# A change to a kernel

A Trainium2 kernel in Tile for eight cores. Each change is traced through the code before it is run; then its result is given, and at the end why.

## The inputs

From the reference program:

~~~python
kernel_name = 'mk_xattn_ffn_d1_seqx_r4_7411a9'
~~~

The reference program's inputs, by name, type and shape, before any split over the cores:

~~~text
x: bfloat16 [2, 512, 256]
ctx_1024: bfloat16 [2, 1024, 256]
L0_xattn_cos: bfloat16 [1024, 32]
L0_xattn_sin: bfloat16 [1024, 32]
L0_xattn_ln_lat_g: bfloat16 [256]
L0_xattn_ln_lat_b: bfloat16 [256]
L0_xattn_ln_ctx_g: bfloat16 [256]
L0_xattn_ln_ctx_b: bfloat16 [256]
L0_xattn_Wq: bfloat16 [256, 1024]
L0_xattn_Wkv: bfloat16 [256, 2048]
L0_xattn_Wo: bfloat16 [1024, 256]
L0_xattn_bo: bfloat16 [256]
L0_ffn_wg: bfloat16 [256, 8]
L0_ffn_W: bfloat16 [8, 256, 256]
L0_ffn_b: bfloat16 [8, 256]
~~~

## The kernel

This version passes the check below.

~~~python
import numpy as np
import concourse.bass as bass
from concourse import mybir
from concourse.masks import make_identity
BF = mybir.dt.bfloat16
F32 = mybir.dt.float32
U32 = mybir.dt.uint32
AF = mybir.ActivationFunctionType
OP = mybir.AluOpType
ET = mybir.EngineType
HD = 64
D = 256
EPS = 1e-5
SHIFT = -60.0
E_HI = float(np.exp(np.float64(11.0 + SHIFT)))
E_LO = float(np.exp(np.float64(-11.0 + SHIFT)))
SCALE = 0.125
NE = 8
CAP = 128.0
GROUPS = [list(range(8))]
ALL = ("core_a", "core_b", "hbm")
def input_shard_spec():
    return {
        "x": ("core_a", ("core_b", "hbm"), None),
        "ctx_1024": ("core_a", ("core_b", "hbm"), None),
        "L0_xattn_Wq": (None, ALL),
    }
def kernel(tc, ins, outs):
    nc = tc.nc
    v, s, g, t, sy = nc.vector, nc.scalar, nc.gpsimd, nc.tensor, nc.sync
    out = outs[0]
    Wkv = ins["L0_xattn_Wkv"]
    with tc.sbuf_pool(name="c", bufs=1) as cp, tc.sbuf_pool(name="w", bufs=2) as wp, \
            tc.psum_pool(name="ps", bufs=1) as pp:
        def big(name):
            return pp.tile([128, 1024], F32, name=name, tag="big", bufs=2)
        def bigb(name):
            return pp.tile([128, 2048], BF, name=name, tag="big", bufs=2)
        def one(name, dt=F32):
            return pp.tile([128, 512 if dt == F32 else 1024], dt, name=name, tag="one", bufs=2)
        def onx(name, shape=(128, 512)):
            return pp.tile(list(shape), F32, name=name, tag="onx", bufs=2)
        x_sb = cp.tile([128, D], BF, name="x_sb")
        ctx_sb = cp.tile([128, 2, D], BF, name="ctx_sb")
        wk_sb = cp.tile([128, 2, 128], BF, name="wk_sb")
        wv_sb = cp.tile([128, 2, 128], BF, name="wv_sb")
        wq_sb = cp.tile([128, 2, 128], BF, name="wq_sb")
        cs_sb = cp.tile([128, 2, 4, 2, 32], BF, name="cs_sb")
        gbr = [cp.tile([4, 128], BF, name=f"gbr{i}") for i in range(2)]
        wo_sb = cp.tile([128, 8, D], BF, name="wo_sb")
        we_sb = [cp.tile([128, 4, 2, D], BF, name=f"we_sb{i}") for i in range(2)]
        weT = cp.tile([128, 2, NE * D], BF, name="weT")
        wg_sb = cp.tile([128, 2, NE], BF, name="wg_sb")
        bo_sb = cp.tile([128, D], BF, name="bo_sb")
        be_sb = cp.tile([NE, D], BF, name="be_sb")
        for i, nm in ((2, "L0_xattn_ln_ctx_g"), (3, "L0_xattn_ln_ctx_b"), (0, "L0_xattn_ln_lat_g"), (1, "L0_xattn_ln_lat_b")):
            j = 2 * (i % 2)
            g.dma_start(out=gbr[i // 2][j:j + 2, :], in_=ins[nm][:].rearrange("(k p) -> k p", p=128))
        pid = sy.partition_id()
        s.dma_start(out=ctx_sb[:], in_=ins["ctx_1024"][0, :, :].rearrange("(p t) d -> p t d", t=2))
        s.dma_start(out=x_sb[:], in_=ins["x"][0, :, :])
        for a, nm in enumerate(("L0_xattn_cos", "L0_xattn_sin")):
            s.dma_start(out=cs_sb[:, a], in_=ins[nm][:, :].rearrange("(g p t) c -> p g t c", g=4, t=2))
        s.preload_act_table_set("natural_log_exp_and_others")
        wkv_v = Wkv[:, :].rearrange("(k p) c -> p k c", p=128)
        sy.dma_start(out=wk_sb[:], in_=wkv_v[:, :, bass.ds(pid * 128, 128)])
        sy.dma_start(out=wq_sb[:], in_=ins["L0_xattn_Wq"][:, :].rearrange("(k p) c -> p k c", p=128))
        sy.dma_start(out=wv_sb[:], in_=wkv_v[:, :, bass.ds(pid * 128 + 1024, 128)])
        we_v = ins["L0_ffn_W"][:, :, :].rearrange("e (q p) h -> p e q h", p=128)
        for e in range(4):
            sy.dma_start(out=we_sb[0][:, e], in_=we_v[:, e])
        sy.dma_start(out=wg_sb[:], in_=ins["L0_ffn_wg"][:, :].rearrange("(k p) e -> p k e", p=128))
        sy.dma_start(out=bo_sb[:], in_=ins["L0_xattn_bo"][:].rearrange("(o d) -> o d", o=1).to_broadcast([128, D]))
        sy.dma_start(out=be_sb[:], in_=ins["L0_ffn_b"][:, :])
        def late_loads():
            sy.dma_start(out=wo_sb[:], in_=ins["L0_xattn_Wo"][:, :].rearrange("(k p) d -> p k d", p=128))
            sy.dma_start(out=we_sb[1][:], in_=we_v[:, 4:8])
        ident = cp.tile([128, 128], BF, name="ident")
        ones_row = cp.tile([1, 128], BF, name="ones_row")
        eps_c = cp.tile([128, 2], F32, name="eps_c")
        va = [cp.tile([128, 8, 2, HD + 1], BF, name=f"va{b}") for b in range(2)]
        zw = cp.tile([128, 512], BF, name="zw")
        wsw = cp.tile([128, 2, 2, HD], BF, name="wsw")
        csx = cp.tile([128, 2, 2, 4, 4, 32], BF, name="csx")
        cT = [cp.tile([128, 2, 512], BF, name=f"cT{i}") for i in range(2)]
        iota_e = cp.tile([128, NE], F32, name="iota_e")
        Lm = cp.tile([128, 128], BF, name="Lm")
        pmt = cp.tile([128, 16, 128], BF, name="pmt")
        pm = cp.tile([128, 8, 128], BF, name="pm")
        st = cp.tile([128, 3, 6], F32, name="st")
        mv = cp.tile([128, 3, 2], F32, name="mv")
        lnv = cp.tile([128, 3], F32, name="lnv")
        rs = cp.tile([128, 3], F32, name="rs")
        xn = cp.tile([128, 1, D], BF, name="xn")
        ctxn = cp.tile([128, 2, D], BF, name="ctxn")
        xTl = cp.tile([128, 2, 2, 64], BF, name="xTl")
        cTl = [cp.tile([128, 2, 128], BF, name=f"cTl{i}") for i in range(2)]
        xall = [cp.tile([128, 8, 2, 64], BF, name=f"xall{i}") for i in range(2)]
        call = [cp.tile([128, 8, 2, 128], BF, name=f"call{i}") for i in range(2)]
        gbf = [cp.tile([128, 4], F32, name=f"gbf{i}") for i in range(2)]
        qT0 = [cp.tile([128, 256], BF, name=f"qT0{n}") for n in range(2)]
        qT1 = cp.tile([128, 2, 256], BF, name="qT1")
        qT = [[qT0[0][:], qT0[1][:]], [qT1[:, 0], qT1[:, 1]]]
        kT = [[cp.tile([128, 512], BF, name=f"kT{b}{i}") for i in range(2)] for b in range(2)]
        on = [[cp.tile([128, 2, 2, HD], BF, name=f"on{b}{n}") for n in range(2)] for b in range(2)]
        ot = cp.tile([128, 8, 2, 64], BF, name="ot")
        rcv = cp.tile([128, 8, 2, 64], BF, name="rcv")
        oh_all = cp.tile([128, 8, NE], BF, name="oh_all")
        ohb = cp.tile([128, NE], BF, name="ohb")
        fin = cp.tile([128, D], BF, name="fin")
        fin_all = [cp.tile([32, 8, D], BF, name=f"fin_all{b}") for b in range(4)]
        def warm(ps, n):
            for _ in range(n):
                t.matmul(ps, zw[:, 0:128], zw[:], start=True, stop=True)
        def rstd(lo, hi, scale, col):
            s.activation(lnv[:, lo:hi], mv[:, lo:hi, 1], AF.Ln, scale=scale, bias=eps_c[:, col:col + 1])
            s.activation(rs[:, lo:hi], lnv[:, lo:hi], AF.Exp, scale=-0.5)
        def norm(dst, src, i):
            v.tensor_scalar(dst, src, mv[:, i, 0:1], rs[:, i:i + 1], op0=OP.subtract, op1=OP.mult)
        def aff(dst, src, gi, k):
            v.tensor_scalar(dst, src, gbf[gi][:, k:k + 1], gbf[gi][:, 2 + k:3 + k], op0=OP.mult, op1=OP.add)
        def load_gb(gi):
            gps = one("gps", BF)
            t.transpose(gps[:, 0:4], gbr[gi][:], ident[0:4, 0:4])
            v.tensor_copy(gbf[gi][:], gps[:, 0:4])
        def cs_build(eng, a, i):
            src = cs_sb[:, a, :, i].unsqueeze(2).to_broadcast([128, 4, 4, 32])
            if eng is s:
                s.copy(csx[:, i, a], src)
            else:
                eng.tensor_copy(csx[:, i, a], src)
        def cs_transp(i):
            cps = bigb("cps")
            for a in range(2):
                for j in range(4):
                    c = a * 512 + j * 128
                    t.transpose(cps[:, c:c + 128], csx[:, i, a, j].rearrange("p r c -> p (r c)"), ident[:])
            return cps
        def transp(tp, c0, src):
            for k in range(2):
                t.transpose(tp[:, c0 + k * 128:c0 + (k + 1) * 128], src[:, k * 128:(k + 1) * 128], ident[:])
        def we_transp(q, tp):
            for k in range(2):
                for e in range(2):
                    for fq in range(2):
                        c = k * 512 + e * 256 + fq * 128
                        ee = 2 * q + e
                        t.transpose(tp[:, c:c + 128], we_sb[ee // 4][:, ee % 4, fq, k * 128:(k + 1) * 128], ident[:])
        def we_evac(eng, q, tp):
            dst, src = weT[:, :, q * 512:(q + 1) * 512], tp[:, 0:1024].rearrange("p (k n) -> p k n", k=2)
            if eng is s:
                s.copy(dst, src)
            else:
                v.tensor_copy(dst, src)
        def mm_k(b, i, kk, g0):
            for w in range(2):
                for k in range(2):
                    lhs = wk_sb[:, k] if w == 0 else wsw[:, k].rearrange("p h c -> p (h c)")
                    t.matmul(kk[:, w * 256:(w + 1) * 256], lhs, call[i][:, b * 4 + g0:b * 4 + g0 + 2, k], start=k == 0, stop=k == 1)
        def ev_k(b, i, kk, eng, g0):
            sl = slice(g0 * 128, (g0 + 2) * 128)
            t1 = wp.tile([128, 2, 256], BF, name="kt1", bufs=2)
            v.tensor_tensor(t1[:], kk[:].rearrange("p (w n) -> p w n", w=2), cT[i][:, :, sl], op=OP.mult)
            eng.tensor_tensor(kT[b][i][:, sl], t1[:, 0], t1[:, 1], op=OP.add)
        def mm_q(b, n, dst):
            for k in range(2):
                t.matmul(dst, wq_sb[:, k], xall[n][:, b * 4:(b + 1) * 4, k], start=k == 0, stop=k == 1)
        def mm_v(b, i, vv):
            for gg in range(4):
                for k in range(2):
                    t.matmul(vv[:, gg * 128:(gg + 1) * 128], call[i][:, b * 4 + gg, k], wv_sb[:, k], start=k == 0, stop=k == 1)
        def ev_v(eng, b, i, vv):
            dst = va[b][:, i * 4:(i + 1) * 4, :, 0:HD]
            src = vv[:, 0:512].rearrange("p (g h c) -> p g h c", g=4, h=2)
            if eng is s:
                s.copy(dst, src)
            else:
                v.tensor_copy(dst, src)
        P = {}
        O = {}
        cnt = {}
        def qk(b, n, i, gp):
            ps = big("sps")
            for u in range(2):
                gg = gp * 2 + u
                for h in range(2):
                    c = h * 512 + u * 256
                    t.matmul(ps[:, c:c + 256], kT[b][i][h * 64:(h + 1) * 64, gg * 128:(gg + 1) * 128],
                             qT[b][n][h * 64:(h + 1) * 64], start=True, stop=True)
            p_sb = wp.tile([128, 2, 2, 256], BF, name="p_sb", bufs=10)
            s.activation(p_sb[:].rearrange("p h i n -> p (h i n)"), ps[:], AF.Exp, scale=SCALE, bias=SHIFT)
            P[b, n, i, gp] = p_sb
        def cl(key):
            v.tensor_scalar(P[key][:], P[key][:], E_HI, E_LO, op0=OP.min, op1=OP.max)
        def av(b, n, i, gp):
            if (b, n) not in O:
                O[b, n] = pp.tile([128, 4, HD + 1], F32, name="ops", tag="onx", bufs=2)
                cnt[b, n] = 0
            for h in range(2):
                for u in range(2):
                    for jj in range(2):
                        cnt[b, n] += 1
                        t.matmul(O[b, n][:, jj * 2 + h], P[b, n, i, gp][:, h, u, jj * 128:(jj + 1) * 128], va[b][:, i * 4 + gp * 2 + u, h],
                                 start=cnt[b, n] == 1, stop=cnt[b, n] == 32, skip_group_check=True)
        def fin_o(b, n):
            rz = wp.tile([128, 4, 1], F32, name="rz", bufs=2)
            v.reciprocal(rz[:], O[b, n][:, :, HD:HD + 1])
            v.tensor_tensor(on[b][n][:].rearrange("p j h d -> p (j h) d"), O[b, n][:, :, 0:HD], rz[:].to_broadcast([128, 4, HD]), op=OP.mult)
        def otr(b, n, tp):
            for jj in range(2):
                t.transpose(tp[:, jj * 128:(jj + 1) * 128], on[b][n][:, jj].rearrange("p h d -> p (h d)"), ident[:])
            v.tensor_copy(ot[:, b * 4:(b + 1) * 4, n], tp[:, 0:256].rearrange("p (s f) -> p s f", f=64))
        with tc.manual_schedule(engines={ET.PE, ET.Activation, ET.DVE, ET.Pool}):
            make_identity(nc, ident[:])
            v.memset(zw[:], 0.0)
            v.memset(ones_row[:], 1.0)
            v.memset(eps_c[:, 0:1], EPS)
            v.memset(eps_c[:, 1:2], EPS * EPS)
            for b in range(2):
                v.memset(va[b][:, :, :, HD:HD + 1], 1.0)
            shared = [xall[0][:], xall[1][:], call[0][:], call[1][:], rcv[:], oh_all[:], fin_all[0][:], fin_all[1][:], fin_all[2][:], fin_all[3][:]]
            with tc.collective(replica_groups=GROUPS, shared_outs=shared, sems=10) as cc:
                def bcast(i, dst, src):
                    cc.remote_dma_broadcast_einops(dst[:], src, remote_sem=cc.sems[i], repeat="R p k n -> S p R k n")
                    cc.wait_inc(cc.sems[i], 16, acquire=[dst[:]])
                def a2a():
                    cc.remote_dma_broadcast_einops(rcv[:], ot[:], remote_sem=cc.sems[3], rearrange="R p S n f -> S p R n f")
                    cc.wait_inc(cc.sems[3], 16, acquire=[rcv[:]])
                wu = big("wu")
                warm(wu[:, 0:512], 8)
                cs_build(g, 0, 0)
                cs_build(g, 1, 0)
                def ln_gather(i):
                    tpc = one("tpc", BF)
                    transp(tpc, 0, ctxn[:, i])
                    for k in range(2):
                        aff(cTl[i][:, k], tpc[:, k * 128:(k + 1) * 128], 1, k)
                v.bn_stats(st[:, 1], ctx_sb[:, 0])
                v.bn_aggr(mv[:, 1], st[:, 1])
                rstd(1, 2, 1.0, 0)
                v.bn_stats(st[:, 2], ctx_sb[:, 1])
                v.bn_stats(st[:, 0], x_sb[:])
                norm(ctxn[:, 0], ctx_sb[:, 0], 1)
                v.bn_aggr(mv[:, 0], st[:, 0])
                v.bn_aggr(mv[:, 2], st[:, 2])
                rstd(0, 1, 1.0 + EPS, 1)
                rstd(2, 3, 1.0, 0)
                load_gb(1)
                ln_gather(0)
                bcast(1, call[0], cTl[0][:])
                g.tensor_copy(wsw[:, :, :, 32:64], wk_sb[:].rearrange("p k (h c) -> p k h c", h=2)[:, :, :, 0:32])
                g.tensor_scalar(wsw[:, :, :, 0:32], wk_sb[:].rearrange("p k (h c) -> p k h c", h=2)[:, :, :, 32:64], -1.0, None, op0=OP.mult)
                cs_build(s, 0, 1)
                cs_build(s, 1, 1)
                warm(wu[:, 0:512], 1)
                load_gb(0)
                norm(xn[:, 0], x_sb[:], 0)
                cps0 = cs_transp(0)
                tpx = one("tpx", BF)
                transp(tpx, 0, xn[:, 0])
                norm(ctxn[:, 1], ctx_sb[:, 1], 2)
                for k in range(2):
                    aff(xTl[:, :, k], tpx[:, k * 128:(k + 1) * 128].rearrange("p (u n) -> p u n", u=2), 0, k)
                bcast(0, xall[0], xTl[:, 0])
                bcast(8, xall[1], xTl[:, 1])
                s.copy(cT[0][:], cps0[:, 0:1024].rearrange("p (a n) -> p a n", a=2))
                ln_gather(1)
                bcast(2, call[1], cTl[1][:])
                tp = one("wtp", BF)
                we_transp(0, tp)
                cps1 = cs_transp(1)
                s.copy(cT[1][:], cps1[:, 0:1024].rearrange("p (a n) -> p a n", a=2))
                we_evac(v, 0, tp)
                g.iota(iota_e[:], pattern=[[1, NE]], base=0, channel_multiplier=0, allow_small_or_imprecise_dtypes=True)
                g.memset(Lm[:], 1.0)
                g.affine_select(out=Lm[:], in_=Lm[:], compare_op=OP.is_ge, fill=0.0, base=-1,
                                pattern=[[1, 128]], channel_multiplier=-1)
                g.memset(pmt[:, 0:8], 1.0)
                g.memset(pmt[:, 8:16], 0.0)
                order = [(b, n, i, gp) for b in range(2) for i in range(2) for n in range(2) for gp in range(2)]
                L = len(order)
                ka = one("ka")
                mm_k(0, 0, ka, 0)
                ev_k(0, 0, ka, v, 0)
                kb = one("kb")
                mm_k(0, 0, kb, 2)
                qa = onx("qa")
                mm_q(0, 0, qa[:, 0:256])
                s.copy(qT[0][0], qa[:, 0:256])
                vv0 = one("vv")
                mm_v(0, 0, vv0)
                qk(*order[0])
                ev_k(0, 0, kb, v, 2)
                qc = onx("qc")
                mm_q(0, 1, qc[:, 0:256])
                v.tensor_copy(qT[0][1], qc[:, 0:256])
                qk(*order[1])
                ev_v(v, 0, 0, vv0)
                for c in range(2):
                    kk = one("kk")
                    mm_k(0, 1, kk, 2 * c)
                    qk(*order[2 + c])
                    ev_k(0, 1, kk, v, 2 * c)
                    cl(order[c])
                def f_v(b, i, eng):
                    vv = one("vv")
                    mm_v(b, i, vv)
                    return lambda: ev_v(eng, b, i, vv)
                def f_q():
                    qq = one("qq")
                    for n in range(2):
                        mm_q(1, n, qq[:, n * 256:(n + 1) * 256])
                    return lambda: s.copy(qT1[:].rearrange("p n c -> p (n c)"), qq[:, 0:512])
                def f_k(b, i, g0, eng):
                    kk = one("kk")
                    mm_k(b, i, kk, g0)
                    return lambda: ev_k(b, i, kk, eng, g0)
                def f_late():
                    v.memset(wo_sb[0:1, 0, 0:1], 0.0)
                    v.memset(we_sb[1][0:1, 0, 0, 0:1], 0.0)
                    late_loads()
                def f_we(q):
                    tp = one("wtp", BF)
                    we_transp(q, tp)
                    we_evac(s, q, tp)
                def f_we1():
                    tp = one("wtp", BF)
                    we_transp(1, tp)
                    return lambda: we_evac(v, 1, tp)
                def f_otr(b, n):
                    tp = one("otp", BF)
                    otr(b, n, tp)
                mid = {0: lambda: f_k(1, 0, 0, g), 1: f_q, 2: lambda: f_k(1, 0, 2, g), 3: lambda: f_v(0, 1, s),
                       4: lambda: f_k(1, 1, 0, g), 5: lambda: f_v(1, 0, s), 6: lambda: f_k(1, 1, 2, g)}
                for m in range(0, 8, 2):
                    for c in (m - 2, m - 1):
                        if c >= 0:
                            av(*order[c])
                    if m == 0:
                        f_late()
                    if m == 6:
                        fin_o(0, 0)
                    for c in (m, m + 1):
                        if c > 1:
                            cl(order[c])
                        if c in mid:
                            mid[c]()()
                    for c in (m + 4, m + 5):
                        qk(*order[c])
                av(*order[6])
                av(*order[7])
                cl(order[8])
                f_otr(0, 0)
                qk(*order[12])
                fin_o(0, 1)
                cl(order[9])
                av(*order[8])
                qk(*order[13])
                cl(order[10])
                f_otr(0, 1)
                g.tensor_copy(pm[:], pmt[:, bass.ds(8 - g.partition_id(), 8), :])
                av(*order[9])
                v11 = f_v(1, 1, v)
                qk(*order[14])
                cl(order[11])
                av(*order[10])
                v11()
                cl(order[12])
                av(*order[11])
                qk(*order[15])
                av(*order[12])
                cl(order[13])
                av(*order[13])
                cl(order[14])
                fin_o(1, 0)
                wt = {}
                wt[1] = one("wtp", BF)
                av(*order[14])
                we_transp(1, wt[1])
                cl(order[15])
                f_otr(1, 0)
                av(*order[15])
                x1 = onx("x1")
                for src in (x_sb, bo_sb):
                    for n in range(2):
                        sl = slice(n * 64, (n + 1) * 64)
                        t.matmul(x1[sl, 0:D], ident[:, sl], src[:], start=src is x_sb, stop=False, skip_group_check=True)
                we_evac(s, 1, wt[1])
                fin_o(1, 1)
                f_otr(1, 1)
                wt[2] = one("wtp", BF)
                we_transp(2, wt[2])
                we_evac(s, 2, wt[2])
                a2a()
                wt[3] = one("wtp", BF)
                we_transp(3, wt[3])
                we_evac(v, 3, wt[3])
                ys = [big("y0"), big("y1")]
                warm(ys[0][:, 0:512], 3)
                for r in range(8):
                    for n in range(2):
                        t.matmul(x1[n * 64:(n + 1) * 64, 0:D], rcv[:, r, n], wo_sb[:, r], start=False, stop=r == 7, skip_group_check=True)
                warm(ys[1][:, 0:512], 5)
                st2 = cp.tile([128, 6], F32, name="st2")
                mv2 = cp.tile([128, 2], F32, name="mv2")
                ln2 = cp.tile([128, 1], F32, name="ln2")
                rs2 = cp.tile([128, 1], F32, name="rs2")
                h_sb = cp.tile([128, D], BF, name="h_sb")
                x1s = cp.tile([128, D], F32, name="x1s")
                hT = cp.tile([128, 2, 128], BF, name="hT")
                ohT = cp.tile([NE, 128], BF, name="ohT")
                v.bn_stats(st2[:], x1[:, 0:D])
                v.bn_aggr(mv2[:], st2[:])
                s.activation(ln2[:], mv2[:, 1:2], AF.Ln, bias=eps_c[:, 0:1])
                s.activation(rs2[:], ln2[:], AF.Exp, scale=-0.5)
                v.tensor_scalar(h_sb[:], x1[:, 0:D], mv2[:, 0:1], None, op0=OP.subtract)
                s.copy(x1s[:], x1[:, 0:D])
                tp = one("htp", BF)
                for k in range(2):
                    t.transpose(tp[:, k * 128:(k + 1) * 128], h_sb[:, k * 128:(k + 1) * 128], ident[:])
                v.tensor_copy(hT[:].rearrange("p k n -> p (k n)"), tp[:, 0:256])
                ys += [one("y2"), onx("y3")]
                lg = onx("lg")
                for k in range(2):
                    t.matmul(lg[:, 0:NE], hT[:, k], wg_sb[:, k], start=k == 0, stop=k == 1)
                ysb = cp.tile([128, NE * D], BF, name="ysb")
                def expert(c):
                    for k in range(2):
                        t.matmul(ys[c][:, 0:512], hT[:, k], weT[:, k, c * 512:(c + 1) * 512], start=k == 0, stop=k == 1)
                def ysb_evac(eng, c):
                    dst, src = ysb[:, c * 512:(c + 1) * 512], ys[c][:, 0:512]
                    if eng is s:
                        s.copy(dst, src)
                    else:
                        v.tensor_copy(dst, src)
                m8 = cp.tile([128, 8], F32, name="m8")
                i8 = cp.tile([128, 8], U32, name="i8")
                nm = cp.tile([128, 1], F32, name="nm")
                esum = cp.tile([128, 1], F32, name="esum")
                ej = cp.tile([128, NE], F32, name="ej")
                gate = cp.tile([128, 1], F32, name="gate")
                ohf = cp.tile([128, NE], F32, name="ohf")
                ohg = cp.tile([128, NE], F32, name="ohg")
                kj = cp.tile([128, NE], F32, name="kj")
                kg = cp.tile([128, 1], F32, name="kg")
                krs = cp.tile([128, 1], F32, name="krs")
                xb = cp.tile([128, D], F32, name="xb")
                dg = cp.tile([128, NE, 128], BF, name="dg")
                expert(0)
                expert(1)
                v.max(m8[:], lg[:, 0:NE])
                v.max_index(i8[:], m8[:], lg[:, 0:NE])
                v.tensor_scalar(ohb[:], iota_e[:], i8[:, 0:1], None, op0=OP.is_equal)
                cc.remote_dma_broadcast_einops(oh_all[:], ohb[:], remote_sem=cc.sems[5], repeat="R p e -> S p R e")
                cc.wait_inc(cc.sems[5], 16, acquire=[oh_all[:]])
                v.tensor_scalar(ohf[:], iota_e[:], i8[:, 0:1], None, op0=OP.is_equal)
                v.tensor_scalar(nm[:], m8[:, 0:1], rs2[:], -1.0, op0=OP.mult, op1=OP.mult)
                for e in (6, 7):
                    g.tensor_scalar(dg[:, e], ident[:], ohf[:, e:e + 1], None, op0=OP.mult)
                ysb_evac(s, 0)
                s.activation(ej[:], lg[:, 0:NE], AF.Exp, bias=nm[:], scale=rs2[:], accum_out=esum[:])
                tpo = one("tpo", BF)
                t.transpose(tpo[0:NE, 0:128], ohb[:], ident[:])
                expert(2)
                expert(3)
                for e in range(6):
                    v.tensor_scalar(dg[:, e], ident[:], ohf[:, e:e + 1], None, op0=OP.mult)
                    if e == 2:
                        v.tensor_copy(ohT[:], tpo[0:NE, 0:128])
                ysb_evac(s, 1)
                ysb_evac(s, 2)
                v.reciprocal(gate[:], esum[:])
                v.tensor_scalar(ohg[:], ohf[:], gate[:], None, op0=OP.mult)
                ysb_evac(v, 3)
                yo = big("yo")
                lb = big("lb")
                t.matmul(lb[:, 0:NE], Lm[:], ohb[:], start=True, stop=False)
                for c in range(8):
                    t.matmul(lb[:, 0:NE], pm[:, c], oh_all[:, c], start=False, stop=c == 7)
                t.matmul(lb[:, 512:512 + D], ohT[:], be_sb[:], start=True, stop=True)
                for e in range(NE):
                    t.matmul(yo[:, 0:D], dg[:, e], ysb[:, e * D:(e + 1) * D], start=e == 0, stop=e == NE - 1)
                v.scalar_tensor_tensor(kj[:], lb[:, 0:NE], CAP, ohg[:], op0=OP.is_lt, op1=OP.mult, accum_out=kg[:])
                v.tensor_scalar(krs[:], kg[:], rs2[:], None, op0=OP.mult)
                v.scalar_tensor_tensor(xb[:], lb[:, 512:512 + D], kg[:], x1s[:], op0=OP.mult, op1=OP.add)
                v.scalar_tensor_tensor(fin[:], yo[:, 0:D], krs[:], xb[:], op0=OP.mult, op1=OP.add)
                fsem = [4, 6, 7, 9]
                for b in range(4):
                    cc.remote_dma_broadcast_einops(fin_all[b][:], fin[b * 32:(b + 1) * 32, :], remote_sem=cc.sems[fsem[b]], repeat="R p f -> S p R f")
                for b in range(4):
                    cc.wait_inc(cc.sems[fsem[b]], 16, acquire=[fin_all[b][:]])
        out_v = out[:, :, :].rearrange("b (j u i) f -> u i (b j) f", u=4, i=32)
        for b in range(4):
            eng = sy if b % 2 == 0 else s
            eng.dma_start(out=out_v[b], in_=fin_all[b][:])
~~~

## The check

Each version is built for the chip and then run in the instruction-level simulator with its race detector on. The run must end, and the outputs must be finite and agree with the reference within bounds. A version can fail by a data race, a semaphore race, a deadlock, NaN or inf, wrong values, a read of memory that it has not written, or a refusal by the build. The simulator fills memory that was never written with NaN and refuses most reads of bytes that still belong to an earlier tile. Tile gives a tile its slot at its first write; tiles of one tag take their slots in the order in which the code first writes them, while other ready work may be reordered; a deadlock over slots is found when the kernel is built.

## Change 1, to the kernel above

~~~diff
--- before.py
+++ after.py
@@ -55,7 +55,7 @@
         be_sb = cp.tile([NE, D], BF, name="be_sb")
         for i, nm in ((2, "L0_xattn_ln_ctx_g"), (3, "L0_xattn_ln_ctx_b"), (0, "L0_xattn_ln_lat_g"), (1, "L0_xattn_ln_lat_b")):
             j = 2 * (i % 2)
-            g.dma_start(out=gbr[i // 2][j:j + 2, :], in_=ins[nm][:].rearrange("(k p) -> k p", p=128))
+            (sy if i < 2 else g).dma_start(out=gbr[i // 2][j:j + 2, :], in_=ins[nm][:].rearrange("(k p) -> k p", p=128))
         pid = sy.partition_id()
         s.dma_start(out=ctx_sb[:], in_=ins["ctx_1024"][0, :, :].rearrange("(p t) d -> p t d", t=2))
         s.dma_start(out=x_sb[:], in_=ins["x"][0, :, :])
@@ -94,9 +94,11 @@
         xn = cp.tile([128, 1, D], BF, name="xn")
         ctxn = cp.tile([128, 2, D], BF, name="ctxn")
         xTl = cp.tile([128, 2, 2, 64], BF, name="xTl")
-        cTl = [cp.tile([128, 2, 128], BF, name=f"cTl{i}") for i in range(2)]
+        cTl0 = cp.tile([128, 2, 2, 64], BF, name="cTl0")
+        cTl1 = cp.tile([128, 2, 128], BF, name="cTl1")
         xall = [cp.tile([128, 8, 2, 64], BF, name=f"xall{i}") for i in range(2)]
-        call = [cp.tile([128, 8, 2, 128], BF, name=f"call{i}") for i in range(2)]
+        call0 = [cp.tile([128, 8, 2, 64], BF, name=f"call0{i}") for i in range(2)]
+        call1 = cp.tile([128, 8, 2, 128], BF, name="call1")
         gbf = [cp.tile([128, 4], F32, name=f"gbf{i}") for i in range(2)]
         qT0 = [cp.tile([128, 256], BF, name=f"qT0{n}") for n in range(2)]
         qT1 = cp.tile([128, 2, 256], BF, name="qT1")
@@ -152,11 +154,16 @@
                 s.copy(dst, src)
             else:
                 v.tensor_copy(dst, src)
+        def ctx_cols(b, i, g0, n, k):
+            if i == 0:
+                w = b * 4 + 2 * (g0 % 2)
+                return call0[g0 // 2][:, w:w + 2 * n, k]
+            return call1[:, b * 4 + g0:b * 4 + g0 + n, k]
         def mm_k(b, i, kk, g0):
             for w in range(2):
                 for k in range(2):
                     lhs = wk_sb[:, k] if w == 0 else wsw[:, k].rearrange("p h c -> p (h c)")
-                    t.matmul(kk[:, w * 256:(w + 1) * 256], lhs, call[i][:, b * 4 + g0:b * 4 + g0 + 2, k], start=k == 0, stop=k == 1)
+                    t.matmul(kk[:, w * 256:(w + 1) * 256], lhs, ctx_cols(b, i, g0, 2, k), start=k == 0, stop=k == 1)
         def ev_k(b, i, kk, eng, g0):
             sl = slice(g0 * 128, (g0 + 2) * 128)
             t1 = wp.tile([128, 2, 256], BF, name="kt1", bufs=2)
@@ -168,7 +175,7 @@
         def mm_v(b, i, vv):
             for gg in range(4):
                 for k in range(2):
-                    t.matmul(vv[:, gg * 128:(gg + 1) * 128], call[i][:, b * 4 + gg, k], wv_sb[:, k], start=k == 0, stop=k == 1)
+                    t.matmul(vv[:, gg * 128:(gg + 1) * 128], ctx_cols(b, i, gg, 1, k), wv_sb[:, k], start=k == 0, stop=k == 1)
         def ev_v(eng, b, i, vv):
             dst = va[b][:, i * 4:(i + 1) * 4, :, 0:HD]
             src = vv[:, 0:512].rearrange("p (g h c) -> p g h c", g=4, h=2)
@@ -218,8 +225,8 @@
             v.memset(eps_c[:, 1:2], EPS * EPS)
             for b in range(2):
                 v.memset(va[b][:, :, :, HD:HD + 1], 1.0)
-            shared = [xall[0][:], xall[1][:], call[0][:], call[1][:], rcv[:], oh_all[:], fin_all[0][:], fin_all[1][:], fin_all[2][:], fin_all[3][:]]
-            with tc.collective(replica_groups=GROUPS, shared_outs=shared, sems=10) as cc:
+            shared = [xall[0][:], xall[1][:], call0[0][:], call0[1][:], call1[:], rcv[:], oh_all[:], fin_all[0][:], fin_all[1][:], fin_all[2][:], fin_all[3][:]]
+            with tc.collective(replica_groups=GROUPS, shared_outs=shared, sems=11) as cc:
                 def bcast(i, dst, src):
                     cc.remote_dma_broadcast_einops(dst[:], src, remote_sem=cc.sems[i], repeat="R p k n -> S p R k n")
                     cc.wait_inc(cc.sems[i], 16, acquire=[dst[:]])
@@ -230,78 +237,91 @@
                 warm(wu[:, 0:512], 8)
                 cs_build(g, 0, 0)
                 cs_build(g, 1, 0)
-                def ln_gather(i):
-                    tpc = one("tpc", BF)
-                    transp(tpc, 0, ctxn[:, i])
-                    for k in range(2):
-                        aff(cTl[i][:, k], tpc[:, k * 128:(k + 1) * 128], 1, k)
                 v.bn_stats(st[:, 1], ctx_sb[:, 0])
                 v.bn_aggr(mv[:, 1], st[:, 1])
                 rstd(1, 2, 1.0, 0)
+                v.bn_stats(st[:, 0], x_sb[:])
+                v.bn_aggr(mv[:, 0], st[:, 0])
+                rstd(0, 1, 1.0 + EPS, 1)
                 v.bn_stats(st[:, 2], ctx_sb[:, 1])
-                v.bn_stats(st[:, 0], x_sb[:])
                 norm(ctxn[:, 0], ctx_sb[:, 0], 1)
-                v.bn_aggr(mv[:, 0], st[:, 0])
                 v.bn_aggr(mv[:, 2], st[:, 2])
-                rstd(0, 1, 1.0 + EPS, 1)
                 rstd(2, 3, 1.0, 0)
+                norm(xn[:, 0], x_sb[:], 0)
                 load_gb(1)
-                ln_gather(0)
-                bcast(1, call[0], cTl[0][:])
+                tpc = one("tpc", BF)
+                transp(tpc, 0, ctxn[:, 0])
+                for k in range(2):
+                    aff(cTl0[:, :, k], tpc[:, k * 128:(k + 1) * 128].rearrange("p (u n) -> p u n", u=2), 1, k)
+                bcast(1, call0[0], cTl0[:, 0])
                 g.tensor_copy(wsw[:, :, :, 32:64], wk_sb[:].rearrange("p k (h c) -> p k h c", h=2)[:, :, :, 0:32])
                 g.tensor_scalar(wsw[:, :, :, 0:32], wk_sb[:].rearrange("p k (h c) -> p k h c", h=2)[:, :, :, 32:64], -1.0, None, op0=OP.mult)
                 cs_build(s, 0, 1)
                 cs_build(s, 1, 1)
-                warm(wu[:, 0:512], 1)
                 load_gb(0)
-                norm(xn[:, 0], x_sb[:], 0)
-                cps0 = cs_transp(0)
                 tpx = one("tpx", BF)
                 transp(tpx, 0, xn[:, 0])
-                norm(ctxn[:, 1], ctx_sb[:, 1], 2)
                 for k in range(2):
                     aff(xTl[:, :, k], tpx[:, k * 128:(k + 1) * 128].rearrange("p (u n) -> p u n", u=2), 0, k)
                 bcast(0, xall[0], xTl[:, 0])
                 bcast(8, xall[1], xTl[:, 1])
-                s.copy(cT[0][:], cps0[:, 0:1024].rearrange("p (a n) -> p a n", a=2))
-                ln_gather(1)
-                bcast(2, call[1], cTl[1][:])
+                bcast(10, call0[1], cTl0[:, 1])
+                cps0 = cs_transp(0)
+                norm(ctxn[:, 1], ctx_sb[:, 1], 2)
+                tpc = one("tpc", BF)
+                transp(tpc, 0, ctxn[:, 1])
+                for k in range(2):
+                    aff(cTl1[:, k], tpc[:, k * 128:(k + 1) * 128], 1, k)
+                bcast(2, call1, cTl1[:])
                 tp = one("wtp", BF)
                 we_transp(0, tp)
                 cps1 = cs_transp(1)
-                s.copy(cT[1][:], cps1[:, 0:1024].rearrange("p (a n) -> p a n", a=2))
                 we_evac(v, 0, tp)
+                def cT0_evac(u):
+                    s.copy(cT[0][:, :, u * 256:(u + 1) * 256].rearrange("p a (j q) -> p a j q", j=4),
+                           cps0[:, 0:1024].rearrange("p (a j u q) -> p u a j q", a=2, j=4, u=2)[:, u])
+                def cT1_evac(u):
+                    s.copy(cT[1][:, :, u * 256:(u + 1) * 256], cps1[:, 0:1024].rearrange("p (a n) -> p a n", a=2)[:, :, u * 256:(u + 1) * 256])
+                cT0_evac(0)
+                cT1_evac(0)
+                cT0_evac(1)
                 g.iota(iota_e[:], pattern=[[1, NE]], base=0, channel_multiplier=0, allow_small_or_imprecise_dtypes=True)
                 g.memset(Lm[:], 1.0)
                 g.affine_select(out=Lm[:], in_=Lm[:], compare_op=OP.is_ge, fill=0.0, base=-1,
                                 pattern=[[1, 128]], channel_multiplier=-1)
                 g.memset(pmt[:, 0:8], 1.0)
                 g.memset(pmt[:, 8:16], 0.0)
-                order = [(b, n, i, gp) for b in range(2) for i in range(2) for n in range(2) for gp in range(2)]
+                order = []
+                for b in range(2):
+                    order += [(b, n, 0, gp) for gp in range(2) for n in range(2)]
+                    order += [(b, n, 1, gp) for n in range(2) for gp in range(2)]
                 L = len(order)
                 ka = one("ka")
                 mm_k(0, 0, ka, 0)
                 ev_k(0, 0, ka, v, 0)
-                kb = one("kb")
-                mm_k(0, 0, kb, 2)
                 qa = onx("qa")
                 mm_q(0, 0, qa[:, 0:256])
                 s.copy(qT[0][0], qa[:, 0:256])
-                vv0 = one("vv")
-                mm_v(0, 0, vv0)
+                cT1_evac(1)
                 qk(*order[0])
-                ev_k(0, 0, kb, v, 2)
                 qc = onx("qc")
                 mm_q(0, 1, qc[:, 0:256])
                 v.tensor_copy(qT[0][1], qc[:, 0:256])
+                kb = one("kb")
+                mm_k(0, 0, kb, 2)
+                ev_k(0, 0, kb, v, 2)
                 qk(*order[1])
+                vv0 = one("vv")
+                mm_v(0, 0, vv0)
+                qk(*order[2])
                 ev_v(v, 0, 0, vv0)
+                qk(*order[3])
+                cl(order[0])
                 for c in range(2):
                     kk = one("kk")
                     mm_k(0, 1, kk, 2 * c)
-                    qk(*order[2 + c])
                     ev_k(0, 1, kk, v, 2 * c)
-                    cl(order[c])
+                cl(order[1])
                 def f_v(b, i, eng):
                     vv = one("vv")
                     mm_v(b, i, vv)
~~~

### Trace

1. Inventory, in diff order.
 - The `gbr` loads: `i` 0 and 1 go to `sy`, 2 and 3 stay on `g`.
 - `cTl`/`call` are split: `cTl0` [128,2,2,64], `cTl1`, `call0[0..1]` [128,8,2,64], `call1`.
 - A new `ctx_cols` feeds `mm_k` and `mm_v`.
 - `shared` names the new tiles; `sems=11`.
 - The prologue is reordered: `ln_gather` inlined, `bcast(10, …)` added, one `warm` removed, `norm(xn)` moved up.
 - `cT` evacuations are cut into halves.
 - `order` interleaves `n` inside `gp` for i=0.
 - The first qk/K/V block is reordered. Tags touched: "one", "onx", "big".

2. Are old names still read? `mm_k` and `mm_v` were the readers of `call`; both now call `ctx_cols`. `cTl[i]` was written in `ln_gather` and read in the two bcasts, all replaced. `tpc` is a local rebinding. Every `gbr` row pair is still loaded: i=0 rows 0:2 and i=1 rows 2:4 of `gbr[0]`, i=2 and 3 of `gbr[1]`. `load_gb` reads them as tracked tiles.

3. Do the K columns match the rotary columns? For i=0, g0=0: w = b*4, `call0[0][:, b*4:b*4+4, k]`, giving 4 ranks × 64 = 256 columns, half u=0. For g0=2: 2*(2%2)=0, so `call0[1]`, the same ranks, half 1. `kT` column is therefore u*256 + j*64 + q. `cT0_evac(u)` writes columns u*256 + j*64 + q from `cps0` viewed as `(a j u q)`, 2·4·2·64 = 1024. They agree. Source and destination are both [128,2,4,64], three free dims, ACT reading PSUM as bf16, which the Trainium skill's PSUM page permits, into SBUF.

4. Does V follow the same order? gg=0: `call0[0]`, w=b*4, ranks 0 and 1. gg=1: w=b*4+2, ranks 2 and 3. gg=2 and 3 repeat on `call0[1]`. So V block gg holds ranks in the order of kT columns gg*128 to gg*128+127. Softmax sums are indifferent to a common permutation. i=1 uses `call1[:, b*4+g0:b*4+g0+n, k]`, the old columns.

5. Is the new stationary operand legal? `ctx_cols(b, i, gg, 1, k)` gives lhsT [128,2,64] with a row step of 128 elements, where it was [128,128]. Dim 0 alone carries the partitions, as the Trainium skill's SBUF page demands, and the later dims are element steps. It has 128 columns in all, equal to the 128 output partitions. The moving operand was already three-dimensional in `mm_k`. A builder check on stationary rank is not printed; this stays a small residual.

6. Semaphores and broadcasts. Indices used: 1, 0, 8, 10, 2, then 3, 5, 4, 6, 7, 9: eleven distinct, maximum 10, and `sems=11`. Each is sent to once per core and waited once at 16. Every core runs the same order, and each wait follows its own send, so no core waits on a send that is itself behind that wait. `cTl0[:, 1]` is written by both `aff` calls before `bcast(10)`, since `cTl0[:, :, k]` fills both u halves for k=0 and 1. Each destination is its own tile in `shared`, acquired.

7. Tag "one", two slots, manual order. gps(1) s0, tpc s1, gps(0) s0 after the `gbf[1]` copy, tpx s1 after the `cTl0` affs, second tpc s0 after the `gbf[0]` copy, wtp s1 after the `xTl` affs, ka s0 after the `cTl1` affs, kb s1 after `we_evac(v, 0, tp)`, vv0 s0 after ka's `ev_k`, kk0 s1 after kb's `ev_k`, kk1 s0 after `ev_v`. DVE order: ev_k(ka), qc copy, ev_k(kb), ev_v(vv0), cl(0), ev_k(kk0), ev_k(kk1), cl(1). PE order: ka, qa, qk0, qc, kb, qk1, vv0, qk2, qk3, kk0, kk1. Each release stands on DVE ahead of anything needing a later PE item: no cycle.

8. Tag "big". wu, cps0, cps1 (after wu's matmuls), then sps0 needs cps0 free and sps1 needs cps1 free. ACT order: cT0(0), cT1(0), cT0(1), qT copy, cT1(1), exp0. Could sps0 wait for an ACT instruction behind exp0? cT0(1) stands before it. sps1 waits on cT1(1), also ahead of exp0. The qT copy depends on qa, which PE issues before qk0. Closed.

9. First reads. qk0 = (0,0,0,0) reads `kT[0][0]` 0:256 and `qT[0][0]`: both written. qk1 = (0,1,0,0) reads `qT[0][1]`, copied just before. qk2 = (0,0,0,1) and qk3 = (0,1,0,1) read 256:512 after ev_k(kb). qk4 and qk5 read `kT[0][1]` from kk0 and kk1; `cT1_evac(1)` precedes the latter. In the m=4 trip qk9 = (1,1,0,0) needs mid 0 and mid 1: done. qk10 = (1,0,0,1) at m=6 needs mid 2: done.

10. Tag "onx" with the new `order`: do two O groups now live together and jam? av(0) opens O(0,0) in qa's slot, av(1) opens O(0,1) in qc's. Each has its own bank, so the first-matmul clear stays inside its own bank. O(0,0) gets orders 0,2,4,5: 4×8=32. `fin_o(0,0)` at m=6 follows av(4) and av(5), so it is complete. O(0,1) gets 1,3,6,7, complete before `fin_o(0,1)`. av(8) opens O(1,0) after `fin_o(0,0)`; av(9) opens O(1,1) after `fin_o(0,1)`. O(1,0) gets 8,10,12,13, and `fin_o(1,0)` follows av(13). x1 then takes that slot. No jam and no partial normalisation.

11. Clamps and `p_sb`. cl(0) and cl(1) still precede av(0) and av(1); the others keep their places. With 10 bufs, qk10 reuses P0, consumed by av(0) at m=2; qk15 reuses P5, consumed at m=6.

12. Statistics. `norm(xn)` follows `rstd(0, 1, …)`, and `norm(ctxn[:, 1], …)` follows `rstd(2, 3, …)`; both use tracked tiles. The dropped `warm` wrote a tile nobody reads. SBUF bytes are unchanged by the split.

13. Forecast. No fault is met. The riskiest new access is the split `call0` against the permuted `cT[0]`, closed by the `"p (a j u q) -> p u a j q"` view matching `w = b * 4 + 2 * (g0 % 2)`. The strided stationary operand is the leftover doubt. A pass is expected.

Verdict before the run: it passes the check (chance of passing: 86 in 100).

### Result

The version was refused by the build.

~~~text
AssertionError: matmul: the stationary operand (lhsT) lowers to [[1024, 128], [128, 2], [1, 64]], which must be a [K, M] pattern with exactly one free dimension (got 3 dims including the partition dim); slice or rearrange lhsT so its free dims merge (the compiler back end: "RHS AP can only have one free dimension")
~~~

## Trying a fix

The message says that a matmul's stationary operand may have one free dimension. Its pattern is `[1024, 128]` over partitions, then `[128, 2]` and `[1, 64]`. Step 5 met this operand and left it as a doubt. A row of `call0` holds 8·2·64 = 1024 elements, so neighbouring ranks at one `k` lie 128 apart while each run is 64: the two dims cannot merge. The line set off is `mm_v`'s, where `ctx_cols(b, 0, gg, 1, k)` became lhsT. In `mm_k` the same view is the moving operand, and was traced first. A repair can feed one rank per stationary operand: rank w+h fills output partitions 64h to 64h+63. This keeps the split broadcasts and `mm_k` as they are; a new `call0` layout would touch both. Context half 1 takes a plain integer index.

~~~diff
--- before.py
+++ after.py
@@ -175,6 +175,11 @@
         def mm_v(b, i, vv):
             for gg in range(4):
-                for k in range(2):
-                    t.matmul(vv[:, gg * 128:(gg + 1) * 128], ctx_cols(b, i, gg, 1, k), wv_sb[:, k], start=k == 0, stop=k == 1)
+                if i == 0:
+                    for h in range(2):
+                        for k in range(2):
+                            t.matmul(vv[h * 64:(h + 1) * 64, gg * 128:(gg + 1) * 128], call0[gg // 2][:, b * 4 + 2 * (gg % 2) + h, k], wv_sb[:, k], start=k == 0, stop=k == 1)
+                else:
+                    for k in range(2):
+                        t.matmul(vv[:, gg * 128:(gg + 1) * 128], call1[:, b * 4 + gg, k], wv_sb[:, k], start=k == 0, stop=k == 1)
         def ev_v(eng, b, i, vv):
             dst = va[b][:, i * 4:(i + 1) * 4, :, 0:HD]
~~~

Each stationary operand is now one run of 64 or 128 elements. The two halves write partitions 0:64 and 64:128, as `x1` already does, and each accumulation group ends before the next starts, so a clear of the written-bits breaks no open sum. Every `vv` element is written and rank order is kept. No tile or slot is added. What remains is a later fault hidden by the refusal, in the new order of `qk` and `av`; recounting found none. Chance of passing: 87 in 100.

The patched version passed the check.

The run confirms that one-rank operands of 64 columns build, and that the split ranks and permuted rotary columns give right values in the simulator; the patched version was not run on a chip. The patch cures the fault and keeps the split broadcasts. It gives up eight full-width V matmuls per first-half block for sixteen of 64 columns. "In `mm_k` the same view" is inexact: `mm_k` takes four ranks, `mm_v` took two. `ctx_cols` would still return the refused pattern to a stationary reader.

## Why change 1 failed

The rule, stated by the message, is that a stationary operand must be a `[K, M]` pattern with exactly one free dimension after lowering. Two dims of more than one element each merge only when the outer step equals the inner step times the inner count; here the outer step is 128 and the inner run is 64 elements at step 1. The moving operand of `mm_k`, which takes several ranks through the same helper, is not refused. Before the change, `call[i][:, b * 4 + gg, k]` indexed a single rank and so left one run of 128 elements.

On a chip. The build refuses this version, so no program exists and nothing reaches a chip.

The trace in hindsight. Step 5 is the one that failed. It asked "Is the new stationary operand legal?", derived the right pattern ("lhsT [128,2,64] with a row step of 128 elements") and answered from the 128 columns in all and from partitions coming from dim 0. It let the moving operand of `mm_k`, already with several free dims, speak for the stationary one. Its close, "this stays a small residual", left open the deciding question. Step 13 then wrote "No fault is met" and called another access the riskiest, although the doubt it left over was the fault.

The code gave a warning: the stationary operands of the passing kernel are one run or merge into one, and `mm_k` flattens `wsw` with `rearrange("p h c -> p (h c)")`. The rule itself is printed only in the message. Steps 3 and 4, on which the column order rests, hold: the patched version keeps that order and passes.

To carry over. When a change re-lays a tile that also serves as a matmul's stationary operand, write out that operand's step and count pairs and check that its free dims merge into one; a moving operand accepted with two free dims does not vouch for it.
